# A change to a kernel

A Trainium2 kernel in Tile for eight cores. Each change is traced through the code before it is run; then its result is given, and at the end why.

## The inputs

From the reference program:

~~~python
kernel_name = 'mk_flamingo_gated_d2_seqx_r8_593f73'
~~~

The reference program's inputs, by name, type and shape, before any split over the cores:

~~~text
x: bfloat16 [16, 128, 128]
ctx_1024: bfloat16 [16, 77, 128]
fside_BxS2_0: bfloat16 [16, 77]
g_xattn: bfloat16 [2]
g_ffn: bfloat16 [2]
L0_xattn_W_out: bfloat16 [128, 128]
L0_xattn_b_out: bfloat16 [128]
L0_ffn_expert_sel: bfloat16 [16, 128]
L0_ffn_keys: bfloat16 [16, 128, 32]
L0_ffn_values: bfloat16 [16, 32, 128]
L0_ffn_route_scale: bfloat16 [1]
L1_xattn_Wq: bfloat16 [128, 1024]
L1_xattn_Wk: bfloat16 [128, 1024]
L1_xattn_Wv: bfloat16 [128, 1024]
L1_xattn_Wo: bfloat16 [1024, 128]
L1_ffn_Wg: bfloat16 [8, 128]
L1_ffn_W1: bfloat16 [8, 128, 512]
L1_ffn_b1: bfloat16 [8, 512]
L1_ffn_W2: bfloat16 [8, 512, 128]
L1_ffn_b2: bfloat16 [8, 128]
~~~

## The kernel

This version passes the check below. Lines that stand in the diff are not repeated here, as marked.

~~~python
import numpy as np
import concourse.bass as bass
from concourse import mybir
from concourse.libnrt import (
    PhysicalAddress,
    get_dma_mask_from_physical,
    logical_to_physical_core_id,
)
F16 = mybir.dt.float16
B16 = mybir.dt.bfloat16
F32 = mybir.dt.float32
ACT = mybir.ActivationFunctionType
ALU = mybir.AluOpType
AX = mybir.AxisListType
ENG = mybir.EngineType
NQ = 128
S2 = 77
D = 128
NB = 2
H = 16
HD = 64
E1 = 16
E2 = 8
HID = 512
CAP = 538.0
EPS = 1e-5
SHARD = ("core_a", "core_b", "hbm")
def input_shard_spec():
    return {
        "x": (SHARD, None, None),
        "ctx_1024": (SHARD, None, None),
        "fside_BxS2_0": (SHARD, None),
    }
def kernel(tc, ins, outs):
    nc = tc.nc
    mm = nc.tensor.matmul
    tr = nc.tensor.transpose
    V_ = nc.vector
    A_ = nc.scalar
    P_ = nc.gpsimd
    h16 = lambda a: np.ascontiguousarray(a).astype(np.float16)
    eye = np.eye(128, dtype=np.float32)
    cen = eye - 1.0 / 128
    upper = np.triu(np.ones((128, 128), np.float32), 1)
    ones = np.ones((128, 128), np.float32)
    cst_d = nc.inline_tensor(h16(np.concatenate([eye, cen, ones], axis=1)), name="cst")
    hsel_np = np.zeros((128, H, S2), np.float32)
    for h in range(H):
        hsel_np[h, h, :] = -1.0
    ex_np = np.zeros((128, 4, 128), np.float32)
    for c in range(4):
        for p in range(128):
            ex_np[c * 4 + p // 32, c, p] = 1.0
    cst2_d = nc.inline_tensor(
        h16(np.concatenate([upper, ex_np.reshape(128, -1), hsel_np.reshape(128, -1)], axis=1)), name="cst2"
    )
    low_np = np.zeros((8, 8, 128), np.float32)
    for p in range(8):
        low_np[p, :p, :] = 1.0
    low_d = nc.inline_tensor(h16(low_np), name="lowranks")
    with (
        tc.sbuf_pool(name="w", bufs=1) as W,
        tc.sbuf_pool(name="h", bufs=16) as HP,
        tc.psum_pool(name="ps", bufs=2) as PS,
        tc.manual_schedule(
            engines={ENG.PE, ENG.Activation, ENG.DVE, ENG.Pool, ENG.SP}
        ),
    ):
        def psum(shape, tag, dtype=F32):
            return PS.tile(shape, dtype, name="ps" + tag, tag=tag)
        cnt_ = [0]
        def sb(shape, dtype=F16, name=None):
            cnt_[0] += 1
            return W.tile(shape, dtype, name=name or f"t{cnt_[0]}")
        ctx = sb([S2, NB, D], B16, "ctx")
        x0 = sb([NQ, NB, D], B16, "x0")
        cst = sb([128, 384], F16, "cst")
        wout = sb([D, D], B16, "wout")
        g5 = sb([1, 5], B16, "g5")
        bout = sb([1, D], B16, "bout")
        wq = sb([D, H * HD], B16, "wq")
        wk = sb([D, H * HD], B16, "wk")
        wv = sb([D, H * HD], B16, "wv")
        sel = sb([E1, D], B16, "sel")
        keys = sb([D, E1, 32], B16, "keys")
        vals = sb([128, 4, D], B16, "vals")
        wo = sb([128, 8, D], B16, "wo")
# ... lines 88 to 94 stand in the diff
        w2 = sb([128, E2, 4, D], B16, "w2")
        w1p = sb([D, E2, HID], F16, "w1p")
        nc.sync.dma_start(out=ctx[:], in_=ins["ctx_1024"].rearrange("b k d -> k b d"))
        A_.dma_start(out=cst[:], in_=cst_d[:, :])
        nc.sync.dma_start(out=x0[:], in_=ins["x"].rearrange("b q d -> q b d"))
        A_.dma_start(out=wout[:], in_=ins["L0_xattn_W_out"][:, :])
        A_.preload_act_table_set("natural_log_exp_and_others")
        P_.dma_start(out=g5[:, 0:2], in_=ins["g_xattn"][None, :])
        P_.dma_start(out=bout[:], in_=ins["L0_xattn_b_out"][None, :])
        P_.dma_start(out=g5[:, 2:4], in_=ins["g_ffn"][None, :])
        P_.dma_start(out=g5[:, 4:5], in_=ins["L0_ffn_route_scale"][None, :])
        nc.sync.dma_start(out=wq[:], in_=ins["L1_xattn_Wq"][:, :])
        nc.sync.dma_start(out=wk[:], in_=ins["L1_xattn_Wk"][:, :])
        nc.sync.dma_start(out=sel[:], in_=ins["L0_ffn_expert_sel"][:, :])
        nc.sync.dma_start(out=keys[:], in_=ins["L0_ffn_keys"].rearrange("e d h -> d e h"))
        nc.sync.dma_start(out=cst2[:], in_=cst2_d[:, :])
        nc.sync.dma_start(
            out=vals[:],
            in_=ins["L0_ffn_values"].rearrange("e h d -> (e h) d").rearrange("(c p) d -> p c d", p=128),
        )
        nc.sync.dma_start(out=wv[:], in_=ins["L1_xattn_Wv"][:, :])
        nc.sync.dma_start(out=wo[:], in_=ins["L1_xattn_Wo"].rearrange("(c p) d -> p c d", p=128))
        I, C, ON = (cst[:, i * 128 : (i + 1) * 128] for i in range(3))
        U = cst2[:, 0:128]
        ex = cst2[:, 128:640].rearrange("p (c m) -> p c m", c=4)
        hsel = cst2[:, 640:].rearrange("p (h k) -> p h k", h=H)
        cnts = sb([8, E1], F16, "cnts")
        mycnt = sb([1, E1], F16, "mycnt")
        gath = [sb([NQ, 8, D], B16, f"gath{b}") for b in range(NB)]
        xo = [sb([NQ, D], B16, f"xo{b}") for b in range(NB)]
        cw = sb([S2, NB, D + 1], F16, "cw")
# ... lines 126 to 171 stand in the diff
        def rstd_act(mv, rs):
# ... lines 173 to 253 stand in the diff
        x1 = sb([NQ, NB, D], F32, "x1")
        def x1_out(dst, b):
# ... lines 256 to 302 stand in the diff
        for b in range(NB):
            V_.scalar_tensor_tensor(
                out=wselp[:, b, 0:E1], in0=lg_ps[:, b, 0], scalar=top[:, b, 3:4], in1=pr[:, b], op0=ALU.is_ge, op1=ALU.mult
            )
        wt_ps2 = psum([128, NB, NQ], "T", F16)
        for b in range(NB):
            tr(wt_ps2[:, b], wselp[:, b], I)
        wselT = sb([128, NB, NQ], F16)
# ... lines 311 to 338 stand in the diff
        rs2 = sb([NQ, NB], F32)
        f_ps = [None, None]
        def x2_out(dst, b):
            V_.scalar_tensor_tensor(
                out=dst[:, b], in0=f_ps[b][:], scalar=fsc[:, b : b + 1], in1=x1[:, b], op0=ALU.mult, op1=ALU.add
            )
        def ffn0_values(b):
            f_ps[b] = psum([NQ, D], "T")
            for c in range(4):
                mm(f_ps[b][:], lhsT=hw[b][:, c], rhs=vals[:, c, :], start=(c == 0), stop=(c == 3))
        x2T = [sb([128, 128]) for b in range(NB)]
        x2n = [sb([NQ, D]) for b in range(NB)]
        x2nT = [sb([128, 128]) for b in range(NB)]
        mTp = [sb([128, NQ]) for b in range(NB)]
        mh = [sb([NQ, H], F32) for b in range(NB)]
        PT = [sb([S2, H, NQ]) for b in range(NB)]
        cx = [sb([NQ, H, HD]) for b in range(NB)]
# ... lines 356 to 361 stand in the diff
            copy(eng, dst, ps[:])
        SG = ((0, 6), (6, 6), (12, 4))
        s_t = {}
        def smax_mm(b, i, tag="A"):
            h0, n = SG[i]
            ps = psum([NQ, 6, S2], tag)
            mm(ps[:, 0:n], lhsT=x2T[b][:], rhs=G4[:, h0 : h0 + n, b, :], start=True, stop=True)
            s_t[b, i] = ps
        def smax(b, i):
            h0, n = SG[i]
            V_.tensor_reduce(out=mh[b][:, h0 : h0 + n], in_=s_t[b, i][:, 0:n], axis=AX.X, op=ALU.max)
        def mscale(b):
            V_.tensor_scalar(out=mpad[b][:, 0:H], in0=mh[b][:], scalar1=rs2[:, b : b + 1], scalar2=None, op0=ALU.mult)
        st_t = {}
        def st_g(b, g):
            ps = psum([S2, 4, NQ], "B")
            st_t[b, g] = ps
            for j in range(4):
                h = g * 4 + j
                mm(ps[:, j], lhsT=G4[:, h, b, :], rhs=x2nT[b][:], start=True, stop=False)
                mm(ps[:, j], lhsT=hsel[:, h, :], rhs=mTp[b][:], start=False, stop=True)
        def st_exp(b, g):
            A_.activation(PT[b][:, g * 4 : g * 4 + 4], st_t[b, g][:], ACT.Exp, scale=HD ** -0.5)
        pv_t = {}
        def pv_mm(b, g):
            ps = psum([NQ, 4, HD + 1], "O")
            pv_t[b, g] = ps
            for j in range(4):
                h = g * 4 + j
                mm(ps[:, j], lhsT=PT[b][:, h, :], rhs=V[:, b, h, :], start=True, stop=True)
        def pv_norm(b, g):
            ps = pv_t[b, g]
            hs = slice(g * 4, g * 4 + 4)
            V_.reciprocal(rd[b][:, hs], ps[:, :, HD])
            V_.tensor_tensor(
                out=cx[b][:, hs],
                in0=ps[:, :, 0:HD],
                in1=rd[b][:, hs].unsqueeze(2).to_broadcast([NQ, 4, HD]),
                op=ALU.mult,
            )
        def cx_tr(b, g, eng, tag="A"):
            ps = psum([128, 2, NQ], tag, F16)
            cxf = cx[b][:].rearrange("p h d -> p (h d)")
            for j in range(2):
                c = g * 2 + j
                tr(ps[:, j], cxf[:, c * 128 : (c + 1) * 128], I)
            copy(eng, cxT[b][:, g * 2 : g * 2 + 2], ps[:])
        def attn_out(b):
            ps = psum([NQ, D], "T")
            for c in range(8):
                mm(ps[:], lhsT=cxT[b][:, c, :], rhs=wo[:, c, :], start=(c == 0), stop=(c == 7))
# ... lines 413 to 492 stand in the diff
            es = slice(q * 2, q * 2 + 2)
            nc.sync.dma_start(out=w1[:, es], in_=ins["L1_ffn_W1"][es].rearrange("e d h -> d e h"))
            nc.sync.dma_start(
                out=w1b[:, es], in_=ins["L1_ffn_W1"][es, 0:1, :].rearrange("e o h -> o e h").to_broadcast([D, 2, HID])
            )
        for q in range(2):
            es = slice(q * 4, q * 4 + 4)
# ... lines 500 to 524 stand in the diff
            V_.tensor_scalar(
# ... lines 526 to 613 stand in the diff
            V_.reciprocal(ro[:], om[:])
            ee = sb([NQ, NB, E2], F32)
            es_ = sb([NQ, NB], F32)
            V_.scalar_tensor_tensor(out=ee[:], in0=th[:], scalar=1.0, in1=ro[:], op0=ALU.add, op1=ALU.mult)
            V_.tensor_reduce(out=es_[:], in_=ee[:], axis=AX.X, op=ALU.add)
# ... lines 619 to 628 stand in the diff
                if b == 1:
                    mm(pf, lhsT=ON, rhs=mk[:, 0].rearrange("p k e -> p (k e)"), start=False, stop=False)
                mm(pf, lhsT=lowm[:], rhs=cnts[:], start=False, stop=False)
                mm(pf_ps[:, b, 1], lhsT=ON[0:8, :], rhs=cnts[:, 0:E2], start=False, stop=True)
            wm = sb([NQ, NB, 2, E2], F32)
            V_.scalar_tensor_tensor(
# ... lines 635 to 659 stand in the diff
                    if rank != 0:
                        cc.remote_dma(
                            gath[b][:, rank],
                            xo[b][:],
                            remote_sem=cc.sems[1 + b],
                            pid=PhysicalAddress.from_phys(phys).pnc,
                            routing_id=arm.pa.rid,
                            dma_engine_mask=get_dma_mask_from_physical(arm.pa.phys, phys),
                        )
                    else:
                        total = 0
                        for r in range(1, 8):
                            total += bin(get_dma_mask_from_physical(_phys_of(arm, r), arm.pa.phys)).count("1")
                        cc.wait_inc(cc.sems[1 + b], total, acquire=[gath[b][:]])
# ... lines 674 to 684 stand in the diff
    return logical_to_physical_core_id(base + rank, arm.node_id_4, trn_type="TRN2")
~~~

## The check

Each version is built for the chip and then run in the instruction-level simulator with its race detector on. The run must end, and the outputs must be finite and agree with the reference within bounds. A version can fail by a data race, a semaphore race, a deadlock, NaN or inf, wrong values, a read of memory that it has not written, or a refusal by the build. The simulator fills memory that was never written with NaN and refuses most reads of bytes that still belong to an earlier tile. Tile gives a tile its slot at its first write; tiles of one tag take their slots in the order in which the code first writes them, while other ready work may be reordered; a deadlock over slots is found when the kernel is built.

## Change 1, to the kernel above

~~~diff
--- before.py
+++ after.py
@@ -88,7 +88,7 @@
         cst2 = sb([128, 128 + 512 + H * S2], F16, "cst2")
         fs = sb([S2, NB], B16, "fs")
         wg = sb([E2, D], B16, "wg")
-        b2 = sb([128, D], B16, "b2")
+        b2 = sb([128, E2 * D], B16, "b2")
         lowm = sb([8, 128], F16, "lowm")
         w1 = sb([D, E2, HID], B16, "w1")
         w1b = sb([D, E2, HID], B16, "w1b")
@@ -126,46 +126,22 @@
         V = sb([S2, NB, H, HD + 1], F16, "V")
         wselp = sb([NQ, NB, 128], F16, "wselp")
         mpad = [sb([NQ, 128], F16, f"mpad{b}") for b in range(NB)]
-        cwb = [sb([NQ, 128], F16, f"cwb{b}") for b in range(NB)]
         x3n = [sb([NQ, D], F16, f"x3n{b}") for b in range(NB)]
-        x3f = [sb([NQ, D], F32, f"x3f{b}") for b in range(NB)]
         epsb = sb([128, 1], F32, "epsb")
         half = sb([128, 1], F32, "half")
         V_.memset(epsb[:], EPS)
         V_.memset(half[:], -0.5)
         V_.memset(cw[:, :, D : D + 1], 1.0)
+        neg1 = sb([128, 4], F32, "neg1")
+        V_.memset(neg1[:], -1.0)
         P_.dma_start(out=fs[:], in_=ins["fside_BxS2_0"].rearrange("b k -> k b"), allow_slow_non_contiguous=True)
         P_.dma_start(out=wg[:], in_=ins["L1_ffn_Wg"][:, :])
-        P_.memset(V[:, :, :, HD : HD + 1], 1.0)
-        P_.memset(wselp[:], 0.0)
-        for b in range(NB):
-            P_.memset(mpad[b][:], 0.0)
-            P_.memset(cwb[b][:], 0.0)
-            P_.memset(x3n[b][:, 0:1], 1.0)
-            P_.memset(x3f[b][:, 0:1], 1.0)
-        P_.memset(b2[:], 0.0)
-        P_.dma_start(out=b2[0:E2], in_=ins["L1_ffn_b2"][:, :])
-        for b in range(NB):
-            P_.memset(gath[b][:], 0.0)
-        ctxT = sb([D, NB, S2], F16, "ctxT")
-        ct_ps = psum([D, NB, S2], "A")
-        for b in range(NB):
-            mm(ct_ps[:, b], lhsT=ctx[:, b, :], rhs=I[0:S2, 0:S2], start=True, stop=True)
-        V_.tensor_copy(ctxT[:], ct_ps[:])
-        x0T = sb([128, NB, 128], F16, "x0T")
-        xt_ps = psum([128, NB, 128], "T")
-        for b in range(NB):
-            mm(xt_ps[:, b], lhsT=x0[:, b], rhs=I, start=True, stop=True)
-        ccT = sb([D, NB, S2], F16, "ccT")
-        cc_ps = psum([D, NB, S2], "A")
-        mm(cc_ps[:], lhsT=C, rhs=ctxT[:], start=True, stop=True)
-        A_.copy(ccT[:], cc_ps[:])
-        V_.tensor_copy(x0T[:], xt_ps[:])
-        woutT = sb([D, D], F16, "woutT")
-        wt_ps = psum([D, D], "B")
-        mm(wt_ps[:], lhsT=wout[:], rhs=I, start=True, stop=True)
-        A_.copy(woutT[:], wt_ps[:])
-        def stats(xs, tag, dst, ln_on_act=True):
+        def copy(eng, dst, src):
+            if eng is A_:
+                A_.copy(dst, src)
+            else:
+                V_.tensor_copy(dst, src)
+        def stats(xs, dst):
             st = sb([NQ, 6], F32)
             V_.bn_stats(st[:], xs)
             V_.bn_aggr(dst, st[:])
@@ -173,81 +149,123 @@
             ln = sb(list(rs.shape), F32)
             A_.activation(ln[:], mv, ACT.Ln, bias=epsb[:])
             A_.activation(rs, ln[:], ACT.Exp, scale=-0.5)
-        mv0 = sb([NQ, NB, 2], F32)
-        rs0 = sb([NQ, NB], F32)
-        for b in range(NB):
-            stats(x0[:, b], "0", mv0[:, b])
-        rstd_act(mv0[:, :, 1], rs0[:])
-        rss = sb([NQ, NB], F32)
-        V_.tensor_scalar(out=rss[:], in0=rs0[:], scalar1=D ** -0.5, scalar2=None, op0=ALU.mult)
-        s_ps = psum([NQ, NB, S2], "T")
-        for b in range(NB):
-            mm(s_ps[:, b], lhsT=x0T[:, b], rhs=ccT[:, b], start=True, stop=True)
-        mx = sb([NQ, NB], F32)
-        V_.tensor_reduce(out=mx[:], in_=s_ps[:], axis=AX.X, op=ALU.max)
-        nb = sb([NQ, NB], F32)
-        V_.scalar_tensor_tensor(out=nb[:], in0=mx[:], scalar=-1.0, in1=rss[:], op0=ALU.mult, op1=ALU.mult)
-        g_ps = psum([128, 5], "A")
-        mm(g_ps[:], lhsT=ON[0:1, :], rhs=g5[:], start=True, stop=True)
-        gt = sb([128, 5], F32)
-        ge = sb([128, 4], F32)
-        A_.activation(ge[:], g_ps[:, 0:4], ACT.Exp, scale=2.0)
-        p0 = sb([NQ, NB, S2], F16)
-        for b in range(NB):
-            A_.activation(p0[:, b], s_ps[:, b], ACT.Exp, bias=nb[:, b : b + 1], scale=rss[:, b : b + 1])
-        V_.tensor_scalar(out=ge[:], in0=ge[:], scalar1=1.0, scalar2=None, op0=ALU.add)
-        V_.reciprocal(gt[:, 0:4], ge[:])
-        V_.tensor_scalar(out=gt[:, 0:4], in0=gt[:, 0:4], scalar1=-2.0, scalar2=1.0, op0=ALU.mult, op1=ALU.add)
-        GX0, GX1, GF0, GF1, RG = (gt[:, i : i + 1] for i in range(5))
-        cw_ps = psum([S2, NB, D], "B")
-        for b in range(NB):
-            mm(cw_ps[:, b], lhsT=ctxT[:, b], rhs=woutT[:], start=True, stop=False)
-            mm(cw_ps[:, b], lhsT=ON[0:1, 0:S2], rhs=bout[:], start=False, stop=True)
-        V_.tensor_scalar(out=cw[:, :, 0:D], in0=cw_ps[:], scalar1=GX0[0:S2], scalar2=None, op0=ALU.mult)
-        pt_ps = psum([S2, NB, NQ], "T", F16)
-        for b in range(NB):
-            tr(pt_ps[:, b], p0[:, b], I)
-        pT = sb([S2, NB, NQ], F16)
-        V_.tensor_copy(pT[:], pt_ps[:])
-        V_.tensor_tensor(out=gt[:, 4:5], in0=g_ps[:, 4:5], in1=gt[:, 2:3], op=ALU.mult)
-        o_ps = psum([NQ, NB, D + 1], "T")
-        for b in range(NB):
-            mm(o_ps[:, b], lhsT=pT[:, b], rhs=cw[:, b], start=True, stop=True)
         wqT = sb([128, 8, D], F16, "wqT")
         KT = sb([128, 8, NB * S2], F16, "KT")
         G = sb([D, H, NB * S2], F16, "G")
         G4 = G[:].rearrange("p h (b k) -> p h b k", b=NB)
+        ctxT = sb([D, NB, S2], F16, "ctxT")
         ctxTf = ctxT[:].rearrange("p b k -> p (b k)")
-        def copy(eng, dst, src):
-            if eng is A_:
-                A_.copy(dst, src)
-            else:
-                V_.tensor_copy(dst, src)
-        def pre_wq(g, tag, eng):
-            ps = psum([128, 4, D], tag)
+        fs32 = sb([S2, NB], F32)
+        pre = {}
+        def wq_mm(g, tag):
+            ps = pre["wq", g] = psum([128, 4, D], tag)
             for j in range(4):
                 c = g * 4 + j
                 mm(ps[:, j], lhsT=wq[:, c * 128 : (c + 1) * 128], rhs=C, start=True, stop=True)
-            copy(eng, wqT[:, g * 4 : g * 4 + 4], ps[:])
-        def pre_k(c0, n, tag, eng):
-            ps = psum([128, 3, NB * S2], tag)
+        def wq_cp(g, eng):
+            copy(eng, wqT[:, g * 4 : g * 4 + 4], pre["wq", g][:])
+        CG = ((0, 3), (3, 3), (6, 2))
+        def k_mm(i, tag):
+            c0, n = CG[i]
+            ps = pre["k", i] = psum([128, 3, NB * S2], tag)
             for j in range(n):
                 c = c0 + j
                 mm(ps[:, j], lhsT=wk[:, c * 128 : (c + 1) * 128], rhs=ctxTf, start=True, stop=True)
-            copy(eng, KT[:, c0 : c0 + n], ps[:, 0:n])
-        def pre_g(par, c0, n, tag, eng):
+        def k_cp(i, eng):
+            c0, n = CG[i]
+            copy(eng, KT[:, c0 : c0 + n], pre["k", i][:, 0:n])
+        def g_mm(par, i, tag):
+            c0, n = CG[i]
             r = slice(par * 64, par * 64 + 64)
-            ps = psum([128, 3, NB * S2], tag)
+            ps = pre["g", par, i] = psum([128, 3, NB * S2], tag)
             for j in range(n):
                 c = c0 + j
                 mm(ps[:, j], lhsT=wqT[r, c, :], rhs=KT[r, c, :], start=True, stop=True)
-            copy(eng, G[:].rearrange("p (c t) k -> p t c k", t=2)[:, par, c0 : c0 + n], ps[:, 0:n])
-        def pre_v(b, g, tag):
-            ps = psum([S2, 8, HD], tag)
+        def g_cp(par, i, eng):
+            c0, n = CG[i]
+            copy(eng, G[:].rearrange("p (c t) k -> p t c k", t=2)[:, par, c0 : c0 + n], pre["g", par, i][:, 0:n])
+        def v_mm(b, g, tag):
+            ps = pre["v", b, g] = psum([S2, 8, HD], tag)
             mm(ps[:].rearrange("p h d -> p (h d)"), lhsT=ctxT[:, b], rhs=wv[:, g * 512 : (g + 1) * 512], start=True, stop=True)
-            A_.activation(V[:, b, g * 8 : g * 8 + 8, 0:HD], ps[:], ACT.Copy, scale=fs32[:, b : b + 1])
-        pre_wq(0, "A", A_)
-        pre_wq(1, "B", A_)
+        def v_cp(b, g):
+            A_.activation(V[:, b, g * 8 : g * 8 + 8, 0:HD], pre["v", b, g][:], ACT.Copy, scale=fs32[:, b : b + 1])
+        ct_ps = psum([D, NB, S2], "A")
+        for b in range(NB):
+            mm(ct_ps[:, b], lhsT=ctx[:, b, :], rhs=I[0:S2, 0:S2], start=True, stop=True)
+        V_.tensor_copy(ctxT[:], ct_ps[:])
+        x0T = sb([128, NB, 128], F16, "x0T")
+        xt_ps = psum([128, NB, 128], "T")
+        for b in range(NB):
+            mm(xt_ps[:, b], lhsT=x0[:, b], rhs=I, start=True, stop=True)
+        A_.copy(x0T[:], xt_ps[:])
+        ccT = sb([D, NB, S2], F16, "ccT")
+        cc_ps = psum([D, NB, S2], "A")
+        mm(cc_ps[:], lhsT=C, rhs=ctxT[:], start=True, stop=True)
+        A_.copy(ccT[:], cc_ps[:])
+        woutT = sb([D, D], F16, "woutT")
+        wt_ps = psum([D, D], "B")
+        mm(wt_ps[:], lhsT=wout[:], rhs=I, start=True, stop=True)
+        mv0 = sb([NQ, NB, 2], F32)
+        rs0 = sb([NQ, NB], F32)
+        for b in range(NB):
+            stats(x0[:, b], mv0[:, b])
+        s_ps = psum([NQ, NB, S2], "T")
+        for b in range(NB):
+            mm(s_ps[:, b], lhsT=x0T[:, b], rhs=ccT[:, b], start=True, stop=True)
+        rstd_act(mv0[:, :, 1], rs0[:])
+        g_ps = psum([128, 5], "B")
+        mm(g_ps[:], lhsT=ON[0:1, :], rhs=g5[:], start=True, stop=True)
+        gt = sb([128, 5], F32)
+        ge = sb([128, 4], F32)
+        g4 = sb([128, 1], F32)
+        A_.activation(ge[:], g_ps[:, 0:4], ACT.Exp, scale=2.0)
+        A_.copy(woutT[:], wt_ps[:])
+        A_.copy(g4[:], g_ps[:, 4:5])
+        mx = sb([NQ, NB], F32)
+        V_.tensor_reduce(out=mx[:], in_=s_ps[:], axis=AX.X, op=ALU.max)
+        rss = sb([NQ, NB], F32)
+        V_.tensor_scalar(out=rss[:], in0=rs0[:], scalar1=D ** -0.5, scalar2=None, op0=ALU.mult)
+        nb = sb([NQ, NB], F32)
+        V_.scalar_tensor_tensor(out=nb[:], in0=mx[:], scalar=-1.0, in1=rss[:], op0=ALU.mult, op1=ALU.mult)
+        wq_mm(0, "O")
+        wq_cp(0, V_)
+        cw_ps = psum([S2, NB, D], "A")
+        for b in range(NB):
+            mm(cw_ps[:, b], lhsT=ctxT[:, b], rhs=woutT[:], start=True, stop=False)
+            mm(cw_ps[:, b], lhsT=ON[0:1, 0:S2], rhs=bout[:], start=False, stop=True)
+        wq_mm(1, "O")
+        k_mm(0, "A")
+        k_mm(1, "B")
+        p0 = sb([NQ, NB, S2], F16)
+        for b in range(NB):
+            A_.activation(p0[:, b], s_ps[:, b], ACT.Exp, bias=nb[:, b : b + 1], scale=rss[:, b : b + 1])
+        P_.tensor_scalar(out=ge[:], in0=ge[:], scalar1=1.0, scalar2=None, op0=ALU.add)
+        P_.tensor_tensor(out=ge[:], in0=ge[:], in1=neg1[:], op=ALU.pow)
+        P_.tensor_scalar(out=gt[:, 0:4], in0=ge[:], scalar1=-2.0, scalar2=1.0, op0=ALU.mult, op1=ALU.add)
+        P_.tensor_tensor(out=gt[:, 4:5], in0=g4[:], in1=gt[:, 2:3], op=ALU.mult)
+        GX0, GX1, GF0, GF1, RG = (gt[:, i : i + 1] for i in range(5))
+        P_.memset(wselp[:], 0.0)
+        P_.memset(V[:, :, :, HD : HD + 1], 1.0)
+        for b in range(NB):
+            P_.memset(mpad[b][:], 0.0)
+            P_.memset(x3n[b][:, 0:1], 1.0)
+        P_.tensor_copy(fs32[:], fs[:])
+        P_.memset(b2[:], 0.0)
+        P_.dma_start(out=b2[0:1], in_=ins["L1_ffn_b2"].rearrange("e d -> (e d)")[None, :])
+        for b in range(NB):
+            P_.memset(gath[b][:], 0.0)
+        pt_ps = psum([S2, NB, NQ], "T", F16)
+        for b in range(NB):
+            tr(pt_ps[:, b], p0[:, b], I)
+        pT = sb([S2, NB, NQ], F16)
+        V_.tensor_copy(pT[:], pt_ps[:])
+        A_.activation(cw[:, :, 0:D], cw_ps[:], ACT.Copy, scale=GX0[0:S2])
+        wq_cp(1, A_)
+        k_cp(0, A_)
+        k_cp(1, V_)
+        o_ps = psum([NQ, NB, D + 1], "T")
+        for b in range(NB):
+            mm(o_ps[:, b], lhsT=pT[:, b], rhs=cw[:, b], start=True, stop=True)
         rc = sb([NQ, NB], F32)
         V_.reciprocal(rc[:], o_ps[:, :, D])
         x1b = sb([NQ, NB, D], F16, "x1b")
@@ -256,47 +274,54 @@
             V_.scalar_tensor_tensor(
                 out=dst[:, b], in0=o_ps[:, b, 0:D], scalar=rc[:, b : b + 1], in1=x0[:, b], op0=ALU.mult, op1=ALU.add
             )
-        for b in range(NB):
-            x1_out(x1b, b)
-        x1t_ps = psum([128, NB, 128], "T", F16)
-        for b in range(NB):
-            tr(x1t_ps[:, b], x1b[:, b], I)
-        x1T = sb([128, NB, 128], F16, "x1T")
-        mv1 = sb([NQ, NB, 2], F32)
-        rs1 = sb([NQ, NB], F32)
-        x1_out(x1, 0)
-        A_.copy(x1T[:], x1t_ps[:])
-        stats(x1[:, 0], "1", mv1[:, 0])
-        x1_out(x1, 1)
-        stats(x1[:, 1], "1", mv1[:, 1])
+        k_mm(2, "B")
+        k_cp(2, A_)
         selT = sb([D, 2, E1], F16)
         sl_ps = psum([D, E1], "A")
         mm(sl_ps[:], lhsT=sel[:], rhs=I[0:E1, 0:E1], start=True, stop=True)
         A_.copy(selT[:, 0], sl_ps[:])
         A_.mul(selT[:, 1], sl_ps[:], -1.0)
         keyC = sb([D, 512], F16)
-        kc_ps = psum([D, 512], "B")
+        kc_ps = psum([D, 512], "O")
         mm(kc_ps[:], lhsT=C, rhs=keys[:].rearrange("p e h -> p (e h)"), start=True, stop=True)
+        for b in range(NB):
+            x1_out(x1b, b)
+        x1t_ps = psum([128, NB, 128], "T", F16)
+        for b in range(NB):
+            tr(x1t_ps[:, b], x1b[:, b], I)
+        x1T = sb([128, NB, 128], F16, "x1T")
+        A_.copy(x1T[:], x1t_ps[:])
+        mv1 = sb([NQ, NB, 2], F32)
+        rs1 = sb([NQ, NB], F32)
+        for b in range(NB):
+            stats(x1b[:, b], mv1[:, b])
         selC = sb([D, 2, E1], F16)
         sc_ps = psum([D, 2, E1], "A")
         mm(sc_ps[:], lhsT=C, rhs=selT[:], start=True, stop=True)
         A_.copy(selC[:], sc_ps[:])
-        A_.copy(keyC[:], kc_ps[:])
-        lg_ps = psum([NQ, NB, 2, E1], "T")
+        lg_ps = psum([NQ, NB, 2, E1], "B")
         for b in range(NB):
             mm(lg_ps[:, b], lhsT=x1T[:, b], rhs=selC[:], start=True, stop=True)
         rstd_act(mv1[:, :, 1], rs1[:])
         pe = sb([NQ, NB, E1], F32)
         top = sb([NQ, NB, 8], F32)
         for b in range(NB):
+            V_.max(top[:, b], lg_ps[:, b, 0])
+        for b in range(NB):
             A_.activation(pe[:, b], lg_ps[:, b, 1], ACT.Exp, scale=rs1[:, b : b + 1])
-            V_.max(top[:, b], lg_ps[:, b, 0])
+        for b in range(NB):
+            x1_out(x1, b)
+        A_.copy(keyC[:], kc_ps[:])
         hr = [sb([128, 4, NQ], F16) for b in range(NB)]
+        h_ps = []
         for b in range(NB):
             ps = psum([128, 4, NQ], "O")
+            h_ps.append(ps)
             for c in range(4):
                 mm(ps[:, c], lhsT=keyC[:, c * 128 : (c + 1) * 128], rhs=x1T[:, b], start=True, stop=True)
             A_.activation(hr[b][:], ps[:], ACT.Relu)
+        g_mm(0, 0, "A")
+        g_mm(1, 0, "A")
         V_.tensor_scalar(out=pe[:], in0=pe[:], scalar1=1.0, scalar2=None, op0=ALU.add)
         pr = sb([NQ, NB, E1], F32)
         V_.reciprocal(pr[:], pe[:])
@@ -311,28 +336,22 @@
         sm = sb([NQ, NB], F32)
         V_.tensor_reduce(out=sm[:], in_=wselp[:, :, 0:E1], axis=AX.X, op=ALU.add)
         V_.tensor_copy(wselT[:], wt_ps2[:])
-        pre_k(0, 3, "A", A_)
-        pre_k(3, 3, "B", A_)
-        pre_k(6, 2, "A", A_)
         V_.tensor_scalar(out=sm[:], in0=sm[:], scalar1=1e-9, scalar2=None, op0=ALU.max)
         rsm = sb([NQ, NB], F32)
         V_.reciprocal(rsm[:], sm[:])
         fsc = sb([NQ, NB], F32)
         V_.scalar_tensor_tensor(out=fsc[:], in0=rsm[:], scalar=RG, in1=rs1[:], op0=ALU.mult, op1=ALU.mult)
-        fs32 = sb([S2, NB], F32)
-        V_.tensor_copy(fs32[:], fs[:])
+        g_cp(0, 0, A_)
+        g_cp(1, 0, A_)
         hw = [sb([128, 4, NQ], F16) for b in range(NB)]
         for b in range(NB):
             ps = psum([128, 4, NQ], "O")
             for c in range(4):
                 mm(ps[:, c], lhsT=ex[:, c, :], rhs=wselT[:, b], start=True, stop=True)
             V_.tensor_tensor(out=hw[b][:], in0=ps[:], in1=hr[b][:], op=ALU.mult)
-        pre_g(0, 0, 3, "B", A_)
-        pre_g(0, 3, 3, "A", A_)
-        pre_g(0, 6, 2, "B", A_)
-        pre_g(1, 0, 3, "A", A_)
-        pre_g(1, 3, 3, "B", A_)
-        pre_g(1, 6, 2, "A", A_)
+        g_mm(0, 1, "B")
+        g_cp(0, 1, A_)
+        g_mm(1, 1, "A")
         x2b = sb([NQ, NB, D], F16, "x2b")
         x2 = sb([NQ, NB, D], F32, "x2")
         mv2 = sb([NQ, NB, 2], F32)
@@ -356,6 +375,8 @@
         rd = [sb([NQ, H], F32) for b in range(NB)]
         cxT = [sb([128, 8, NQ]) for b in range(NB)]
         x3 = [sb([NQ, D], F32) for b in range(NB)]
+        x3h = [sb([NQ, D]) for b in range(NB)]
+        x3l = [sb([NQ, D]) for b in range(NB)]
         def transp(dst, src, eng, tag="T"):
             ps = psum([128, NQ], tag, F16)
             tr(ps[:], src, I)
@@ -413,80 +434,83 @@
             V_.scalar_tensor_tensor(out=x3[b][:], in0=ps[:], scalar=GX1, in1=x2[:, b], op0=ALU.mult, op1=ALU.add)
         def x2_norm(b):
             V_.tensor_scalar(
-                out=x2n[b][:], in0=x2[:, b], scalar1=mv2[:, b, 0:1], scalar2=rs2[:, b : b + 1], op0=ALU.subtract, op1=ALU.mult
+                out=x2n[b][:], in0=x2b[:, b], scalar1=mv2[:, b, 0:1], scalar2=rs2[:, b : b + 1], op0=ALU.subtract, op1=ALU.mult
             )
         ffn0_values(0)
         x2_out(x2b, 0)
-        x2_out(x2, 0)
-        transp(x2T[0][:], x2b[:, 0], A_)
+        transp(x2T[0][:], x2b[:, 0], A_, "B")
+        g_cp(1, 1, A_)
+        g_mm(0, 2, "O")
+        g_mm(1, 2, "O")
+        stats(x2b[:, 0], mv2[:, 0])
         ffn0_values(1)
-        stats(x2[:, 0], "2", mv2[:, 0])
-        rstd_act(mv2[:, 0, 1:2], rs2[:, 0:1])
-        for i in range(2):
-            smax_mm(0, i)
         x2_out(x2b, 1)
+        smax_mm(0, 0)
+        stats(x2b[:, 1], mv2[:, 1])
+        rstd_act(mv2[:, :, 1], rs2[:])
+        transp(x2T[1][:], x2b[:, 1], A_, "B")
+        g_cp(0, 2, A_)
+        g_cp(1, 2, A_)
+        smax_mm(0, 1)
+        smax(0, 0)
         x2_norm(0)
-        transp(x2nT[0][:], x2n[0][:], A_)
-        smax(0, 0)
+        x2_norm(1)
+        smax(0, 1)
         smax_mm(0, 2)
-        x2_out(x2, 1)
-        transp(x2T[1][:], x2b[:, 1], A_)
-        smax(0, 1)
-        pre_v(0, 0, "O")
-        pre_v(0, 1, "O")
+        transp(x2nT[0][:], x2n[0][:], A_, "B")
+        transp(x2nT[1][:], x2n[1][:], A_, "B")
         smax(0, 2)
         mscale(0)
-        transp(mTp[0][:], mpad[0][:], V_)
-        stats(x2[:, 1], "2", mv2[:, 1])
-        rstd_act(mv2[:, 1, 1:2], rs2[:, 1:2])
+        v_mm(0, 0, "O")
+        v_cp(0, 0)
+        v_mm(0, 1, "O")
+        v_cp(0, 1)
+        smax_mm(1, 0)
+        smax(1, 0)
+        transp(mTp[0][:], mpad[0][:], V_, "B")
         st_g(0, 0)
         st_exp(0, 0)
-        smax_mm(1, 0)
         smax_mm(1, 1)
-        x2_norm(1)
-        smax(1, 0)
+        smax(1, 1)
         st_g(0, 1)
         st_exp(0, 1)
-        transp(x2nT[1][:], x2n[1][:], A_)
+        smax_mm(1, 2)
+        smax(1, 2)
+        mscale(1)
+        v_mm(1, 0, "O")
+        v_cp(1, 0)
+        v_mm(1, 1, "O")
+        v_cp(1, 1)
         pv_mm(0, 0)
-        smax_mm(1, 2)
         st_g(0, 2)
         st_exp(0, 2)
+        transp(mTp[1][:], mpad[1][:], V_, "A")
         pv_norm(0, 0)
-        smax(1, 1)
+        st_g(0, 3)
         pv_mm(0, 1)
-        cx_tr(0, 0, A_, "T")
-        st_g(0, 3)
         st_exp(0, 3)
-        smax(1, 2)
-        mscale(1)
-        transp(mTp[1][:], mpad[1][:], V_)
+        cx_tr(0, 0, V_)
         pv_norm(0, 1)
         st_g(1, 0)
+        pv_mm(0, 2)
         st_exp(1, 0)
-        pv_mm(0, 2)
-        cx_tr(0, 1, A_)
+        cx_tr(0, 1, V_)
         pv_norm(0, 2)
         st_g(1, 1)
+        pv_mm(0, 3)
         st_exp(1, 1)
-        pv_mm(0, 3)
         cx_tr(0, 2, V_)
         pv_norm(0, 3)
         st_g(1, 2)
-        pre_v(1, 0, "O")
+        pv_mm(1, 0)
         st_exp(1, 2)
         cx_tr(0, 3, V_)
-        pre_v(1, 1, "O")
+        x2_out(x2, 0)
+        pv_norm(1, 0)
+        st_g(1, 3)
         attn_out(0)
-        pv_mm(1, 0)
-        st_g(1, 3)
         st_exp(1, 3)
         A_.preload_act_table_set("gelu_and_others")
-        lw = [sb([D, E2], F16) for i in range(2)]
-        wgc = sb([E2, D], F16)
-        wg0 = sb([E2, 1], F32)
-        wgl = sb([E2, D], F16)
-        wgf = sb([E2, D], F32)
         pid = nc.sync.partition_id()
         nc.sync.dma_start(out=lowm[:], in_=low_d[bass.ds(pid, 1), :, :].rearrange("a r q -> (a r) q"))
         for q in range(4):
@@ -500,25 +524,35 @@
             nc.sync.dma_start(out=w2[:, es], in_=ins["L1_ffn_W2"][es].rearrange("e (p c) d -> p e c d", c=4))
         for e in range(E2):
             P_.tensor_tensor(out=w1p[:, e], in0=w1[:, e], in1=w1b[:, e], op=ALU.subtract)
-        P_.dma_start(out=w1p[0:1], in_=ins["L1_ffn_b1"][None, :, :])
-        P_.tensor_copy(wg0[:], wg[:, 0:1])
-        P_.tensor_scalar(out=wgf[:], in0=wg[:], scalar1=wg0[:], scalar2=None, op0=ALU.subtract)
-        P_.tensor_copy(wgc[:], wgf[:])
-        P_.tensor_tensor(out=wgl[:], in0=wgf[:], in1=wgc[:], op=ALU.subtract)
+            if e % 4 == 3:
+                P_.dma_start(out=w1p[0:1, e - 3 : e + 1], in_=ins["L1_ffn_b1"][None, e - 3 : e + 1, :])
         w1v = w1p[:].rearrange("p e (m c) -> p e c m", c=4)
         mv3 = sb([NQ, NB, 2], F32)
         ve3 = sb([NQ, NB], F32)
         rs3 = sb([NQ, NB], F32)
         x3nT = [sb([128, 128]) for b in range(NB)]
-        x3l = [sb([NQ, D]) for b in range(NB)]
-        x3lT = [sb([128, 128]) for b in range(NB)]
-        lg = sb([NQ, NB, E2], F32)
+        x3T = [sb([128, 2, 128]) for b in range(NB)]
         vt = sb([NQ, NB, 8], F32)
         mk = sb([NQ, NB, 2, E2], F16)
-        for b in range(NB):
-            P_.memset(x3l[b][:, 0:1], 0.0)
+        th = sb([NQ, NB, E2], F32)
+        hrs = sb([NQ, NB], F32)
+        hm = sb([NQ, NB], F32)
+        def gate_weights():
+            wgT = sb([D, E2], F16)
+            ps = psum([D, E2], "T")
+            mm(ps[:], lhsT=wg[:], rhs=I[0:E2, 0:E2], start=True, stop=True)
+            V_.tensor_copy(wgT[:], ps[:])
+            ps = psum([D, E2], "T")
+            mm(ps[:], lhsT=C, rhs=wgT[:], start=True, stop=True)
+            V_.tensor_copy(wgh[:], ps[:])
+            V_.tensor_tensor(out=wgl[:], in0=ps[:], in1=wgh[:], op=ALU.subtract)
+        wgh = sb([D, E2], F16)
+        wgl = sb([D, E2], F16)
+        def split3(b):
+            V_.tensor_copy(x3h[b][:], x3[b][:])
+            V_.tensor_tensor(out=x3l[b][:], in0=x3[b][:], in1=x3h[b][:], op=ALU.subtract)
         def ln3_stats(b):
-            stats(x3[b][:], "3", mv3[:, b])
+            stats(x3[b][:], mv3[:, b])
             V_.tensor_scalar(out=ve3[:, b : b + 1], in0=mv3[:, b, 1:2], scalar1=EPS, scalar2=None, op0=ALU.add)
             P_.tensor_tensor(out=rs3[:, b : b + 1], in0=ve3[:, b : b + 1], in1=half[:], op=ALU.pow)
         def ln3_norm(b):
@@ -526,88 +560,102 @@
                 out=x3n[b][:, 1:D], in0=x3[b][:, 1:D], scalar1=mv3[:, b, 0:1], scalar2=rs3[:, b : b + 1],
                 op0=ALU.subtract, op1=ALU.mult,
             )
-        def ln3_low(b):
-            V_.tensor_scalar(
-                out=x3f[b][:, 1:D], in0=x3[b][:, 1:D], scalar1=mv3[:, b, 0:1], scalar2=rs3[:, b : b + 1],
-                op0=ALU.subtract, op1=ALU.mult,
-            )
-            V_.tensor_tensor(out=x3l[b][:, 1:D], in0=x3f[b][:, 1:D], in1=x3n[b][:, 1:D], op=ALU.subtract)
-        def gate_weights():
-            for i, src in enumerate((wgc, wgl)):
-                ps = psum([D, E2], "T", F16)
-                tr(ps[:], src[:], I[0:E2, 0:E2])
-                V_.tensor_copy(lw[i][:], ps[:])
-        def gate_mm(b):
-            ps = psum([NQ, E2], "T")
-            mm(ps[:], lhsT=x3nT[b][:], rhs=lw[0][:], start=True, stop=False)
-            mm(ps[:], lhsT=x3nT[b][:], rhs=lw[1][:], start=False, stop=False)
-            mm(ps[:], lhsT=x3lT[b][:], rhs=lw[0][:], start=False, stop=True)
-            V_.tensor_copy(lg[:, b], ps[:])
-            V_.max(vt[:, b], lg[:, b])
-            for k in range(2):
-                V_.tensor_scalar(out=mk[:, b, k], in0=lg[:, b], scalar1=vt[:, b, k : k + 1], scalar2=None, op0=ALU.is_equal)
+        def tr3(b):
+            ps = psum([128, 2, 128], "T", F16)
+            tr(ps[:, 0], x3h[b][:], I)
+            tr(ps[:, 1], x3l[b][:], I)
+            V_.tensor_copy(x3T[b][:], ps[:])
+        l_ps = [None, None]
+        def gate(b):
+            ps = l_ps[b] = psum([NQ, E2], "T")
+            mm(ps[:], lhsT=x3T[b][:, 0], rhs=wgh[:], start=True, stop=False)
+            mm(ps[:], lhsT=x3T[b][:, 0], rhs=wgl[:], start=False, stop=False)
+            mm(ps[:], lhsT=x3T[b][:, 1], rhs=wgh[:], start=False, stop=True)
+            V_.max(vt[:, b], ps[:])
+            V_.tensor_tensor(
+                out=mk[:, b],
+                in0=ps[:].unsqueeze(1).to_broadcast([NQ, 2, E2]),
+                in1=vt[:, b, 0:2].unsqueeze(2).to_broadcast([NQ, 2, E2]),
+                op=ALU.is_equal,
+            )
+        def gate_tanh(b):
+            V_.tensor_scalar(out=hrs[:, b : b + 1], in0=rs3[:, b : b + 1], scalar1=0.5, scalar2=None, op0=ALU.mult)
+            V_.scalar_tensor_tensor(
+                out=hm[:, b : b + 1], in0=vt[:, b, 0:1], scalar=-1.0, in1=hrs[:, b : b + 1], op0=ALU.mult, op1=ALU.mult
+            )
+            A_.activation(th[:, b], l_ps[b][:], ACT.Tanh, scale=hrs[:, b : b + 1], bias=hm[:, b : b + 1])
         hT = {}
-        def w1_unit(b, e, tag):
-            ps = psum([128, 4, NQ], tag)
+        units = [(b, e) for b in range(NB) for e in range(E2)]
+        def w1_unit(i):
+            b, e = units[i]
+            ps = psum([128, 4, NQ], "AB"[i % 2])
             for c in range(4):
                 mm(ps[:, c], lhsT=w1v[:, e, c], rhs=x3nT[b][:], start=True, stop=True)
-            hT[b, e] = HP.tile([128, 4, NQ], F16, name="hT", tag="hT")
-            A_.activation(hT[b, e][:], ps[:], ACT.Gelu)
-        acc = [sb([NQ, D], F32) for b in range(NB)]
-        cwt = sb([NQ, NB, E2], F32)
-        def w2_unit(b, e, tag):
-            ps = psum([NQ, D], tag)
+            hT[i] = HP.tile([128, 4, NQ], F16, name="hT", tag="hT")
+            A_.activation(hT[i][:], ps[:], ACT.Gelu)
+        y16 = [sb([NQ, E2, D]) for b in range(NB)]
+        y_ps = {}
+        def w2_unit(i):
+            b, e = units[i]
+            q = i // 4
+            if i % 4 == 0:
+                y_ps[q] = psum([NQ, 4, D], "O")
+                mm(
+                    y_ps[q][:].rearrange("p e d -> p (e d)"), lhsT=ON, rhs=b2[:, (e // 4) * 512 : (e // 4) * 512 + 512],
+                    start=True, stop=False,
+                )
             for c in range(4):
-                mm(ps[:], lhsT=hT[b, e][:, c], rhs=w2[:, e, c, :], start=(c == 0), stop=(c == 3))
-            dst = acc[b][:] if e < E2 - 1 else xo[b][:]
-            V_.scalar_tensor_tensor(
-                out=dst, in0=ps[:], scalar=cwt[:, b, e : e + 1], in1=acc[b][:], op0=ALU.mult, op1=ALU.add
-            )
-        ln3_stats(0)
-        pv_norm(1, 0)
-        cx_tr(1, 0, A_)
-        pv_mm(1, 1)
-        pv_mm(1, 2)
-        pv_norm(1, 1)
-        cx_tr(1, 1, V_)
-        ln3_norm(0)
-        transp(x3nT[0][:], x3n[0][:], V_)
-        w1_unit(0, 0, "B")
-        pv_mm(1, 3)
-        pv_norm(1, 2)
-        cx_tr(1, 2, V_)
-        w1_unit(0, 1, "B")
-        pv_norm(1, 3)
-        cx_tr(1, 3, V_)
-        gate_weights()
-        attn_out(1)
-        ln3_stats(1)
-        w1_unit(0, 2, "B")
-        ln3_low(0)
-        transp(x3lT[0][:], x3l[0][:], V_)
-        ln3_norm(1)
-        transp(x3nT[1][:], x3n[1][:], V_)
-        w1_unit(0, 3, "B")
-        ln3_low(1)
-        transp(x3lT[1][:], x3l[1][:], V_)
-        gate_mm(0)
-        gate_mm(1)
-        tot_ps = psum([1, E1], "O")
-        for b in range(NB):
-            mm(tot_ps[:], lhsT=ON[:, 0:1], rhs=mk[:, b].rearrange("p k e -> p (k e)"), start=(b == 0), stop=(b == 1))
-        V_.tensor_copy(mycnt[:], tot_ps[:])
-        hm = sb([NQ, NB], F32)
-        V_.tensor_scalar(out=hm[:], in0=vt[:, :, 0], scalar1=-0.5, scalar2=None, op0=ALU.mult)
-        th = sb([NQ, NB, E2], F32)
-        for b in range(NB):
-            A_.activation(th[:, b], lg[:, b], ACT.Tanh, scale=0.5, bias=hm[:, b : b + 1])
-        for e in range(4, 8):
-            w1_unit(0, e, "AB"[e % 2])
+                mm(y_ps[q][:, e % 4], lhsT=hT[i][:, c], rhs=w2[:, e, c, :], start=False, stop=(c == 3))
+        def y_cp(q, eng):
+            b, half_ = divmod(q, 2)
+            copy(eng, y16[b][:, half_ * 4 : half_ * 4 + 4], y_ps[q][:])
         with tc.collective(
             replica_groups=[list(range(8))], shared_outs=[cnts[:], gath[0][:], gath[1][:]], sems=3
         ) as cc:
+            gate_weights()
+            split3(0)
+            ln3_stats(0)
+            cx_tr(1, 0, V_)
+            pv_mm(1, 1)
+            pv_mm(1, 2)
+            pv_norm(1, 1)
+            x2_out(x2, 1)
+            cx_tr(1, 1, V_)
+            ln3_norm(0)
+            transp(x3nT[0][:], x3n[0][:], V_)
+            pv_mm(1, 3)
+            w1_unit(0)
+            pv_norm(1, 2)
+            cx_tr(1, 2, V_)
+            w1_unit(1)
+            pv_norm(1, 3)
+            cx_tr(1, 3, V_)
+            attn_out(1)
+            split3(1)
+            w1_unit(2)
+            ln3_stats(1)
+            tr3(1)
+            tr3(0)
+            gate(1)
+            gate(0)
+            tot_ps = psum([1, E1], "O")
+            for b in range(NB):
+                mm(tot_ps[:], lhsT=ON[:, 0:1], rhs=mk[:, b].rearrange("p k e -> p (k e)"), start=(b == 0), stop=(b == 1))
+            V_.tensor_copy(mycnt[:], tot_ps[:])
             inc = cc.remote_dma_broadcast_einops(cnts[:], mycnt[:], remote_sem=cc.sems[0], repeat="R p f -> S (R p) f")
             cc.wait_inc(cc.sems[0], inc, acquire=[cnts[:]])
+            ln3_norm(1)
+            transp(x3nT[1][:], x3n[1][:], V_)
+            w1_unit(3)
+            gate_tanh(0)
+            gate_tanh(1)
+            w2_unit(0)
+            w1_unit(4)
+            w2_unit(1)
+            w1_unit(5)
+            w2_unit(2)
+            w1_unit(6)
+            w2_unit(3)
             om = sb([NQ, NB, E2], F32)
             V_.tensor_scalar(out=om[:], in0=th[:], scalar1=-1.0, scalar2=1.0, op0=ALU.mult, op1=ALU.add)
             ro = sb([NQ, NB, E2], F32)
@@ -619,10 +667,15 @@
             re = sb([NQ, NB], F32)
             V_.reciprocal(re[:], es_[:])
             V_.tensor_scalar(out=re[:], in0=re[:], scalar1=GF1, scalar2=None, op0=ALU.mult)
-            eg = sb([NQ, NB, E2], F32)
+            eg = sb([NQ, NB, 2, E2], F32)
             for b in range(NB):
-                V_.tensor_scalar(out=eg[:, b], in0=ee[:, b], scalar1=re[:, b : b + 1], scalar2=None, op0=ALU.mult)
-            pf_ps = psum([NQ, NB, 2, E2], "O")
+                for k in range(2):
+                    V_.scalar_tensor_tensor(
+                        out=eg[:, b, k], in0=ee[:, b], scalar=re[:, b : b + 1], in1=mk[:, b, k], op0=ALU.mult, op1=ALU.mult
+                    )
+            y_cp(0, V_)
+            w1_unit(7)
+            pf_ps = psum([NQ, NB, 2, E2], "T")
             for b in range(NB):
                 pf = pf_ps[:, b].rearrange("p k e -> p (k e)")
                 mm(pf, lhsT=U, rhs=mk[:, b].rearrange("p k e -> p (k e)"), start=True, stop=False)
@@ -635,25 +688,28 @@
                 out=wm[:].rearrange("p b k e -> p (b k e)"),
                 in0=pf_ps[:].rearrange("p b k e -> p (b k e)"),
                 scalar=CAP,
-                in1=mk[:].rearrange("p b k e -> p (b k e)"),
+                in1=eg[:].rearrange("p b k e -> p (b k e)"),
                 op0=ALU.is_lt,
                 op1=ALU.mult,
             )
-            ws = sb([NQ, NB, E2], F32)
-            V_.tensor_tensor(out=ws[:], in0=wm[:, :, 0], in1=wm[:, :, 1], op=ALU.add)
-            V_.tensor_tensor(out=cwt[:], in0=ws[:], in1=eg[:], op=ALU.mult)
-            cwT = [sb([128, NQ]) for b in range(NB)]
-            for b in range(NB):
-                V_.tensor_copy(cwb[b][:, 0:E2], cwt[:, b])
-                transp(cwT[b][:], cwb[b][:], V_)
-                ps = psum([NQ, D], "T")
-                mm(ps[:], lhsT=cwT[b][:], rhs=b2[:], start=True, stop=True)
-                V_.tensor_tensor(out=acc[b][:], in0=ps[:], in1=x3[b][:], op=ALU.add)
-            for e in range(E2):
-                w2_unit(0, e, "OT"[e % 2])
-                w1_unit(1, e, "AB"[e % 2])
+            cwt = sb([NQ, NB, E2], F32)
+            V_.tensor_tensor(out=cwt[:], in0=wm[:, :, 0], in1=wm[:, :, 1], op=ALU.add)
+            dg = [sb([NQ, E2, NQ]) for b in range(NB)]
+            def diag(b, e, eng):
+                if eng is A_:
+                    A_.activation(dg[b][:, e], I, ACT.Copy, scale=cwt[:, b, e : e + 1])
+                else:
+                    V_.tensor_scalar(out=dg[b][:, e], in0=I, scalar1=cwt[:, b, e : e + 1], scalar2=None, op0=ALU.mult)
+            acc = [None, None]
+            def combine(b, e0, e1):
+                if e0 == 0:
+                    acc[b] = psum([NQ, D], "T")
+                for e in range(e0, e1):
+                    mm(acc[b][:], lhsT=dg[b][:, e], rhs=y16[b][:, e], start=(e == 0), stop=(e == E2 - 1))
+            def finish(b):
+                V_.tensor_tensor(out=xo[b][:], in0=acc[b][:], in1=x3[b][:], op=ALU.add)
             def send(b):
-                nc.sync.dma_start(out=out_b(0, b), in_=xo[b][:])
+                nc.sync.dma_start(out=outs[0][b], in_=xo[b][:])
                 for arm in tc.SwitchCoreId([ENG.Pool], n=512):
                     rank = arm.logical % 8
                     phys = _phys_of(arm, 0)
@@ -674,11 +730,38 @@
                 nc.sync.dma_start(
                     out=outs[0].rearrange("(r b) q d -> q b r d", b=NB)[:, b, 1:8], in_=gath[b][:, 1:8]
                 )
-            def out_b(r, b):
-                return outs[0][r * NB + b]
+            for e in range(E2):
+                diag(0, e, V_)
+            w2_unit(4)
+            w1_unit(8)
+            w2_unit(5)
+            w1_unit(9)
+            combine(0, 0, 4)
+            w2_unit(6)
+            w1_unit(10)
+            w2_unit(7)
+            y_cp(1, V_)
+            w1_unit(11)
+            w2_unit(8)
+            combine(0, 4, 8)
+            finish(0)
             send(0)
             for e in range(E2):
-                w2_unit(1, e, "OT"[e % 2])
+                diag(1, e, V_)
+            w1_unit(12)
+            w2_unit(9)
+            w1_unit(13)
+            w2_unit(10)
+            w1_unit(14)
+            w2_unit(11)
+            y_cp(2, V_)
+            w1_unit(15)
+            combine(1, 0, 4)
+            for i in range(12, 16):
+                w2_unit(i)
+            y_cp(3, V_)
+            combine(1, 4, 8)
+            finish(1)
             send(1)
 def _phys_of(arm, rank):
     base = arm.logical % 128 - arm.logical % 8
~~~

### Trace

**Step 1. The diff, hunk by hunk.**
- `b2` grows from [128, 128] to [128, 1024] bf16.
- `cwb` and `x3f` go. `neg1`, the early `copy` and the new `stats` come. Memsets and `fs32` move.
- The preamble is split into mm/cp pairs (`wq_mm`, `k_mm`, `g_mm`, `v_mm`). Its tanh of the gates moves to Pool. PSUM tags A, B, T and O are reassigned.
- `lg_ps` moves from tag T to B. Statistics read `x1b`.
- `fs32` and the old `pre_k`/`pre_g` calls leave the routing part.
- `x3h` is added, and `x3l` moves here.
- The attention order is rewritten. Several `transp` calls now name "B" or "A", and `x2_out(x2, …)` moves late.
- The gate is computed from split `x3` and centred `Wg`. `l_ps` stays in PSUM. `gate_tanh`, `y16` and `y_ps` are added.
- `eg` gains a k dimension. Diagonal matmuls combine into `acc` on T. The sends are rescheduled.

**Step 2. Tags A and B, two slots each.** Is any slot wanted before its reader is in the code?
- A: `ct_ps`, `cc_ps`, `cw_ps`, `k_mm(0)`, `sl_ps`, `sc_ps`, `g(0,0)`, `g(1,0)`, `g(1,1)`. `sl_ps` follows `A_.activation(cw…)`, and `sc_ps` follows `k_cp(0, A_)`. `g_mm(1, 1, "A")` follows `g_cp(0, 0, A_)`.
- A, middle: `smax_mm(0, 2)` follows `smax(0, 0)`, and `smax_mm(1, 2)` follows `smax(1, 0)`.
- B: `wt_ps`, `g_ps`, `k_mm(1)`, `k_mm(2)`, `lg_ps`, `g(0,1)`, `x2T[0]`. `k_mm(1, "B")` comes after `A_.copy(woutT[:], wt_ps[:])`. The `x2T[0]` transpose comes after the `wselp` reads of `lg_ps`.
- B, late: `st_g(1, 3)` follows `st_exp(1, 1)`.

Each reader precedes the reuse, so A and B hold no cycle.

**Step 3. Tag O.** `wq_mm(1, "O")` has its own slot beside `wq_mm(0)`. `kc_ps` follows `wq_cp(0, V_)`. The two `h` tiles follow `wq_cp(1, A_)` and `A_.copy(keyC[:], kc_ps[:])`. `pv_mm(1, 3)` follows `pv_norm(1, 1)`, and `tot_ps` follows `pv_norm(1, 2)`. `y_ps[2]` opens at `w2_unit(8)`, after `y_cp(0, V_)` and `y_cp(1, V_)`. `y_ps[3]` opens at `w2_unit(12)`, after `y_cp(2, V_)`. Tag O closes.

**Step 4. New writers and operands.**
- `GX0` is written on Pool before `A_.activation(cw…, scale=GX0[0:S2])`. Pool reads `g4` in SBUF, copied by `A_.copy(g4[:], g_ps[:, 4:5])`, so no PSUM operand reaches Pool.
- `neg1` is memset before the `ALU.pow` that reads it.
- `smax_mm(0, 0)` reads heads 0–5, filled by `g_cp(0,0)` and `g_cp(1,0)`. Heads 6–11 need `g_cp(0,1)` and `g_cp(1,1)`, which precede `smax_mm(0, 1)`. Heads 12–15 need `g_cp(0,2)` and `g_cp(1,2)`, which precede `smax_mm(0, 2)`.
- `fs32` is written by `P_.tensor_copy(fs32[:], fs[:])` before `v_cp`.
- `wgh` and `wgl` are assigned in the source after `def gate_weights` but before its call.

All of these have a writer.

**Step 5. The y accumulation.** `y_ps[q]` is [128, 4, 128] fp32, 2048 bytes, one bank. The bias matmul over 512 columns has `start=True`; the sixteen following ones have `start=False`. The Trainium skill's PSUM page says that a first matmul clears the bank's written bits and sets those of its columns, so the others add. `b2` is zero outside row 0 (`P_.memset(b2[:], 0.0)`, then `b2[0:1]`), so ones times `b2` is the bias on every token. Columns `(e // 4) * 512` are 0 or 512. The values hold.

**Step 6. Tag T, first half.** The tiles are `xt_ps`, `s_ps`, `pt_ps`, `o_ps`, `x1t_ps`, `wt_ps2`, `f_ps[0]`, `f_ps[1]`. `wt_ps2` needs `o_ps` or `x1t_ps` gone; the `x1T` copy and the second `x1_out(x1, b)` loop are before it. `attn_out(0)` needs `f_ps[0]` gone; `x2_out(x2, 0)` stands just above. `f_ps[1]`, however, is read by `x2_out(x2, 1)`, inside the collective and after `gate_weights()`. Does `gate_weights()` block? If it may take the slot that `attn_out(0)` frees through its `x3[0]` read, it proceeds, and its second tile follows the `wgT` read of the first in the same way. The slots come from a free pool, so one rotating slot suffices. This place is open only if slots alternate strictly.

**Step 7. Tag T, second half.** After `x2_out(x2, 1)` both slots rotate: `x3nT[0]`, `attn_out(1)`, `tr3(1)`, `tr3(0)`, each read by a Vector instruction at once. Then:
- `gate(1)`: `ps = l_ps[b] = psum([NQ, E2], "T")`, taking slot one.
- `gate(0)`: the same line, taking slot two once `x3T[0]` is copied out.

When are these tiles released? Their last reader is not `V_.max` or `is_equal`, but `A_.activation(th[:, b], l_ps[b][:], ACT.Tanh, …)` in `gate_tanh(b)`. The code order after the gates is:

`ln3_norm(1)`
`transp(x3nT[1][:], x3n[1][:], V_)`
`w1_unit(3)`
`gate_tanh(0)`
`gate_tanh(1)`

`transp` is `def transp(dst, src, eng, tag="T")`, and this call gives no tag. Its tile is a third live T tile against `bufs=2`. `tot_ps` in between is tag O and does not help.

**Step 8. Following the wait.** Does any other line free a T slot before that transpose? `l_ps[1]` and `l_ps[0]` are the only T tiles live, and each waits for its tanh. Tracing the queues in code order:
- PE: `tr(ps[:], src, I)` for `x3nT[1]` needs a T slot, hence a tanh.
- ACT: the tanh of `gate_tanh(0)` is behind the Gelu of `w1_unit(3)`, whose matmuls are behind that same transpose on PE.
- DVE: `hrs` and `hm`, which the tanh takes as scale and bias, are behind `copy(eng, dst, ps[:])` of that transpose.

So transpose waits for tanh, and tanh waits for the transpose, by two paths. A free pool does not help here, since both slots are truly occupied. Later T users (`pf_ps`, `acc`) are behind the same point.

**Step 9. Could order be changed to escape?** Other ready work may be moved by Tile, and `hrs`, `hm` and the tanh do not depend on the transpose by data. But the pool scope opens `tc.manual_schedule(engines={ENG.PE, ENG.Activation, ENG.DVE, ENG.Pool, ENG.SP})`, naming all five engines, and the code is interleaved by hand. The natural reading is that these queues keep code order, and then nothing moves past the blocked instructions. Some doubt about how this scheduling mode behaves remains.

**Step 10. The tail.** `w1_unit(8)` is the first unit to read `x3nT[1]`, after its transpose in the code. `dg[b]` is written before each `combine`. `acc[0]` is read by `finish(0)` before `acc[1]` opens. `cwt` comes from `wm`, masked by `eg`, which carries `mk`. No second fault appears there.

**Step 11. Forecast.** The first obstacle expected is the slot cycle of tag T: two `l_ps` tiles held for `gate_tanh`, with a third T tile demanded before it. It does not depend on timing, and the build should find it. The weaker place is `gate_weights()` while `f_ps[1]` is held, and it would be of the same kind. A deadlock is expected.

Verdict before the run: it deadlocks (chance of passing: 14 in 100).

### Result

The version deadlocked.

~~~text
concourse.bass_interp.DeadlockException: Deadlock detected!
Tile psT_800 (needed by I-801, InstMatmult from kernel.py::382) is waiting for a slot of tag 'T' of pool 'ps' (bufs=2); all of that tag's slots are held by psT_781, psT_787.
If the tiles on a line above must be live at the same time, raise bufs= for their tag or give some of them another tag.
Core 0, ins I-802, InstTensorCopy from kernel.py::143 deadlocked waiting for instruction I-801, InstMatmult from kernel.py::382 to complete in instruction I-802
Core 0, ins I-804, InstMatmult from kernel.py::593 deadlocked waiting for instruction I-801, InstMatmult from kernel.py::382 to start in instruction I-804
Core 0, ins I-805, InstMatmult from kernel.py::593 deadlocked waiting for instruction I-804, InstMatmult from kernel.py::593 to start in instruction I-805
Core 0, ins I-806, InstMatmult from kernel.py::593 deadlocked waiting for instruction I-805, InstMatmult from kernel.py::593 to start in instruction I-806
Core 0, ins I-809, InstActivation from kernel.py::595 deadlocked waiting for instruction I-805, InstMatmult from kernel.py::593 to complete in instruction I-809
Core 0, ins I-809, InstActivation from kernel.py::595 deadlocked waiting for instruction I-807, InstMatmult from concourse/ker
~~~

## Trying a fix

Steps 7 and 8 found this fault. The holders psT_781 and psT_787 match the two `l_ps` tiles of tag T; psT_800 is the `x3nT[1]` transpose at line 382, with `bufs=2`. A repair can supply that transpose a slot independent of `gate_tanh`; tag A keeps the new instruction order.

~~~diff
--- before.py
+++ after.py
@@ -646,5 +646,5 @@
             cc.wait_inc(cc.sems[0], inc, acquire=[cnts[:]])
             ln3_norm(1)
-            transp(x3nT[1][:], x3n[1][:], V_)
+            transp(x3nT[1][:], x3n[1][:], V_, "A")
             w1_unit(3)
             gate_tanh(0)
~~~

Tag A last served `cx_tr(1, 3, V_)` and `w1_unit(2)`; both readers stand before the transpose, so a slot comes free without the tanh. Unit 4 then reuses A behind the Gelu of unit 2, and `pf_ps` follows both tanhs. No buffer is added. The remaining risk is a fault in the collective tail or in the gate values that the deadlock hid; counting the later tiles of T, O, A and B shows no further cycle. Chance of passing: 82 in 100.

The patched version stopped with an error in the simulator.

~~~text
concourse.bass_interp.WorkerFailure: Worker process crashed during simulation: 1 (exit code 1), 2 (exit code 1), 3 (exit code 1), 4 (exit code 1), 5 (exit code 1), 6 (exit code 1), 7 (exit code 1), 8 (exit code 1)
Worker 1 raised RuntimeError: I-829: start=False matmul into psO_816 outside an open accumulation group in that PSUM bank (none started, already stopped, or the data belongs to another group): missing start=True?
(The other workers' errors are in this exception's `raised`, and on stderr.)
~~~

### A second try, on top of the first

The first fault is gone: the build reached simulation, and a fault which it hid shows. I-829 is a `start=False` matmul into psO_816, outside an open group. Counting on from I-809 in the first message, psO_816 is `y_ps[0]`, I-817 its bias matmul with `start=True`, I-818 to I-821 are `w2_unit(0)`, and `w1_unit(4)` runs to I-828; I-829 is the first matmul of `w2_unit(1)`. I-821 carries `stop=(c == 3)`, which closes the group that the bias opened over the bank, though three experts are still to be added. Step 5 checked only the start flags. The stop must come once per tile, on the fourth expert's last matmul. A new start per expert would drop the bias. `combine`, `gate` and the prefix sums already stop only at their last matmul.

~~~diff
--- before.py
+++ after.py
@@ -606,5 +606,5 @@
                 )
             for c in range(4):
-                mm(y_ps[q][:, e % 4], lhsT=hT[i][:, c], rhs=w2[:, e, c, :], start=False, stop=(c == 3))
+                mm(y_ps[q][:, e % 4], lhsT=hT[i][:, c], rhs=w2[:, e, c, :], start=False, stop=(i % 4 == 3 and c == 3))
         def y_cp(q, eng):
             b, half_ = divmod(q, 2)
~~~

Each of the four `y_ps` tiles now has one start and, sixteen matmuls later, one stop, and `y_cp(q, …)` reads only after that stop. The final stop covers one quarter of the bank, as the last matmul on `pf_ps` already does before a whole-tile read. No slot or order changes. What remains is the unseen tail after I-829: the diagonal combine, the sends, and values near the gate's ties. Chance of passing: 83 in 100.

The patched version passed the check.

The run confirms both edits together: the `x3nT[1]` transpose no longer needs a T slot, and each `y_ps` tile stops once. The patched version was not run on a chip. It cures the slot cycle and the group error with the new instruction order kept, but that transpose now shares the two A slots with the units. Moving both `gate_tanh` calls above the transpose looks like another place to mend; no run tested it. The second try's comparison with `pf_ps` needs a correction: the last matmul there covers 8 of its tile's 32 columns, a quarter of the tile and not of the bank.

## Why change 1 failed

A slot is held until its tile's last reader, and where no other slot of the tag can come free, that reader must not queue behind the tile which waits for the slot. The rule comes from the message and the code order. In the earlier kernel `gate_mm` also used `T`, but `V_.tensor_copy(lg[:, b], ps[:])` copied the result out at once and the tanh read `lg`, so no later `T` tile had to wait for the tanh. The `x3nT[1]` transpose also stood before both `gate_mm` calls there.

The deadlock hid a second fault. The simulator refuses a `start=False` matmul after the group's stop, even where the stopping matmul covered one expert's quarter of the bank. Before the change each expert had its own tile with its own start and stop. The shared tile with one bias start needs one stop, after the last expert. The Trainium skill's PSUM page says that setting `last_mm`, the last-matmul flag of a group, has no observable effect on hardware. By that page the chip's written bits alone would let the later experts add; the early stop is a fault of the declared group, which the check enforces. The second edit therefore satisfies the check and, by that page, changes nothing in what the chip adds.

On a chip. The build stops while the instructions are being ordered, so no program exists and nothing reaches a chip.

The trace in hindsight. Steps 7 and 8 decided the first result, and they hold. Step 9 rested on a reading of `manual_schedule`; in the run nothing moved the tanh ahead of the blocked queues. Step 6 left `gate_weights()` open "only if slots alternate strictly"; the first stop came later, and the patched version keeps those lines, so that doubt is closed too.

Step 5 followed the written bits through `start=` and did not ask where `stop=(c == 3)` ends the group. Its account of the additions stands, but the check refuses the flags. Step 10 looked at the tail's readers and writers and not at this flag, so its "No second fault appears there" is false: the later `w2_unit` calls in the tail carry the same early stop. Steps 2 and 3 sampled the `A`, `B` and `O` users; the patched version shows no cycle there.

To carry over. When a change makes a later instruction read a PSUM tile directly instead of an early copy, count the tiles of that tag live up to the new last reader, including helpers that use the tag by default. Check too whether that reader queues behind the tile left waiting for a slot. When several groups are merged under one start, move the stop as well: one, on the last matmul.
